# A change to a kernel

A Trainium2 kernel in raw Bass. Each change is traced through the code before it is run; then its result is given, and at the end why.

## The inputs

The reference program's inputs, by name, type and shape:

~~~text
x: float32 [6250, 512]
src: int32 [100000]
dst: int32 [100000]
L0_gnn_eps: float32 []
L0_gnn_W1: float32 [512, 1024]
L0_gnn_b1: float32 [1024]
L0_gnn_g1: float32 [1024]
L0_gnn_be1: float32 [1024]
L0_gnn_W2: float32 [1024, 512]
L0_gnn_b2: float32 [512]
L0_gnn_g2: float32 [512]
L0_gnn_be2: float32 [512]
L1_gnn_W: float32 [512, 512]
L1_gnn_b: float32 [512]
L1_gnn_gamma: float32 [512]
L1_gnn_beta: float32 [512]
~~~

## The kernel

This version passes the check below. Parts that the changes do not touch are left out, as marked.

~~~python
import concourse.bass as bass
from concourse import mybir
from contextlib import ExitStack
F32 = mybir.dt.float32
F32R = mybir.dt.float32r
BF16 = mybir.dt.bfloat16
I16 = mybir.dt.int16
I32 = mybir.dt.int32
ALU = mybir.AluOpType
ACT = mybir.ActivationFunctionType
AX = mybir.AxisListType
BN_EPS = 1e-05
LN_EPS = 1e-05
P = 128
class Shapes:
    def __init__(self, n, d, e, h):
# ... lines 17 to 19 left out
        self.PAIRS = self.TILES // 2
        self.W = 2 * self.NT
# ... lines 22 to 28 left out
        assert self.CHUNKS % self.STRIDE == 0 and e % P
# ... lines 30 to 32 left out
        assert self.CHUNKS % self.SLOTS[0] == 0
        self.SPLIT = (8, 2)
# ... lines 35 to 40 left out
    def split_places(self, layer):
        return [2 * k + 1 for k in range(self.SPLIT[layer])]
# ... lines 43 to 62 left out
class Setup:
    def __init__(self, nc, z, m, sem, at, room):
        self.nc, self.z, self.m = nc, z, m
        T, R = z.TILES, z.ROW_BLOCKS
# ... lines 67 to 69 left out
        def sb(name, shape, dt=F32, size=4):
# ... lines 71 to 74 left out
            assert at - top <= room
# ... lines 76 to 91 left out
        self.first = sb("first", [1, T + 2])
# ... lines 93 to 104 left out
        self.src_ps = [m.bank(2)[:, 0:half], m.bank(3)[:, 0:P * R - half]]
        self.dst_ps = [m.bank(4)[:, 0:half], m.bank(5)[:, 0:P * R - half]]
        self.row_ps = m.bank(0)[0:1, 0:T + 2]
        self.falls_ps, self.shift_ps = m.bank(1)[0:1, 0:1], m.bank(1)[:, 1:2]
        self.first_ps, self.weight_ps = m.bank(7)[0:T, 126:127], m.bank(7)[0:T, 127:128]
        self.vecs_ps = m.bank(7)[:, 0:m.VECS]
# ... lines 111 to 133 left out
    def sync(self, sp):
        z, m = self.z, self.m
        R = z.ROW_BLOCKS
# ... lines 137 to 145 left out
        for out, edges, after, landed in ((self.dst_rows, m.dst_d, 0, self.dst_in), (self.src_rows, m.src_d, 0, self.src_in),
                                          (self.next_rows, m.dst_d, 1, self.next_in)):
# ... lines 148 to 157 left out
    def scalar(self, act):
# ... lines 159 to 168 left out
        nc.scalar.activation(m.vecs[:], self.vecs_ps, ACT.Copy).then_inc(self.vecs_done, 1)
        act.wait_ge(self.vecs_done, 1)
    def gpsimd(self, pool):
        nc, z, m = self.nc, self.z, self.m
        T, R = z.TILES, z.ROW_BLOCKS
# ... lines 174 to 191 left out
        nc.gpsimd.sem_inc(self.waited, 1)
    def tensor(self, pe):
        nc, z, m = self.nc, self.z, self.m
        T, R = z.TILES, z.ROW_BLOCKS
# ... lines 196 to 202 left out
        for b in range(R):
            last = turn(self.dst_ps, self.dst_f, b)
        last.then_inc(self.dst_turned, 1)
        pe.wait_ge(self.compared, 1)
        for b in range(R):
            last = nc.tensor.matmul(self.row_ps, m.ones[:, 0:1], self.is_before[:, b, :], start=b == 0, stop=b == R - 1)
        last.then_inc(self.row_counted, 1)
        pe.wait_ge(self.src_made, 1)
        for b in range(1, R):
            last = turn(self.src_ps, self.src_f, b)
        last.then_inc(self.src_turned, 1)
# ... lines 214 to 224 left out
        for n, (a, b) in enumerate(((0, self.need_cut), (self.need_cut, z.CHUNKS))):
            last = nc.tensor.matmul(m.bank(4 + n)[0:1, 0:b - a], self.weight_column[:], self.at_least[:, a:b],
                                    start=True, stop=True)
        last.then_inc(self.need_summed, 1)
# ... lines 229 to 231 left out
    def vector(self, dve):
        nc, z, m = self.nc, self.z, self.m
        T, R = z.TILES, z.ROW_BLOCKS
# ... lines 235 to 239 left out
        first, flags = self.first, self.flags
# ... lines 241 to 250 left out
        nc.vector.sem_inc(self.dst_made, 1)
# ... lines 252 to 262 left out
        link(nc.vector.tensor_tensor(self.over[:], self.row_ps[:, 2:T + 2], first[:, 1:T + 1], ALU.subtract))
        nc.vector.tensor_tensor(self.weight[:], first[:, 0:T], first[:, 1:T + 1], ALU.subtract)
# ... lines 265 to 275 left out
        for out, base, more in ((m.groups, 1.0, z.ALL_GROUPS - 1.0), (m.rounds, 1.0, z.PAIRS - 1.0),
# ... lines 277 to 288 left out
        nc.vector.sem_inc(self.src_done, 1)
# ... lines 290 to 296 left out
        for n, (a, b) in enumerate(((0, self.need_cut), (self.need_cut, z.CHUNKS))):
            link(nc.vector.scalar_tensor_tensor(self.need[:, a:b], m.bank(4 + n)[0:1, 0:b - a], 2.0 - z.WINDOW,
                                                self.index[0:1, a:b], ALU.add, ALU.add))
        link(nc.vector.tensor_tensor(self.need_all[:], self.need_all[:], self.need[:], ALU.subtract))
        link(nc.vector.scalar_tensor_tensor(self.need[:], self.need_all[:], flags[:, 1:2], self.need[:], ALU.mult,
                                            ALU.add))
        for S, table in zip(z.SLOTS, m.need):
# ... lines 304 to 314 left out
        nc.vector.sem_inc(self.control_ready, 1)
def gather_phase(nc, z, m, layer):
    KM = z.KH if layer == 0 else z.KD
    OWN_PARTS = 16 * len(sprayed(z.NT))
    SPLIT = z.SPLIT[layer]
    WINDOW = z.WINDOW
    SPLIT_AT, ORDER = z.split_places(layer), z.order(layer)
    WHOLE_AT = [p for p in range(WINDOW) if p not in SPLIT_AT]
    HALVES = KM // 2
    USES = z.PAIRS * z.ALL_GROUPS
    S = z.SLOTS[layer]
# ... lines 326 to 330 left out
    assert PART <= CUT and ORDER[-1] in WHOLE_AT
# ... lines 332 to 338 left out
    with ExitStack() as ctx:
# ... lines 340 to 342 left out
        if layer == 0:
# ... lines 344 to 346 left out
            assert CUT <= z.W2_SLOTS
        else:
            ring = m.ring
        rows_hi, rows_lo = sb("rows_hi", [P, SPLIT, z.D], F32R), sb("rows_lo", [P, SPLIT, z.D], F32R)
        select = [sb(f"select{h}", [P, WINDOW - SPLIT, z.NT]) for h in range(2)]
        select_r = [sb(f"select_r{h}", [P, SPLIT, z.NT], F32R) for h in range(2)]
        local = [sb(f"local{h}", [P, WINDOW]) for h in range(2)]
        own = [sb(f"own{h}", [z.NT, z.D]) for h in range(2)]
        sums = [sb(f"sums{h}", [z.NT, z.D]) for h in range(2)]
        sumsT_hi = sb("sumsT_hi", [P, z.KD, z.W], F32R)
        sumsT_lo = sb("sumsT_lo", [P, z.KD, z.W], F32R)
        staged = m.staged[layer]
        if layer == 0:
            hidden = m.hidden
        else:
            edge_count = [sb(f"edge_count{h}", [P, 2, z.NT], BF16) for h in range(2)]
            lone = [sb(f"lone{h}", [z.NT, 1]) for h in range(2)]
        gathered = [sem(f"gathered{s}") for s in range(S)]
        landed = sem("landed")
        staged_in = two("staged_in")
        used = sem("used")
        local_done = two("local_done")
        select_done = two("select_done")
        split_hi = sem("split_hi")
        split_lo = sem("split_lo")
        split_used = sem("split_used")
        own_in = two("own_in")
        sums_done = two("sums_done")
        agg_zeroed = sem("agg_zeroed")
        counts_zeroed = sem("counts_zeroed")
        turned = sem("turned")
        hi_done = sem("hi_done")
        lo_done = sem("lo_done")
        product_done = sem("product_done")
        product_out = sem("product_out")
        out_done = sem("out_done")
        stats_done = sem("stats_done")
        last_stats = sem("last_stats")
        counted = two("counted")
        waited = sem("waited")
        ended = sem("ended")
        lone_done = sem("lone_done")
        weights_in = sem("weight_in")
        weights_hi = sem("weights_hi")
        weights_lo = sem("weights_lo")
        weight_turned = sem("weight_turned")
        w3_ps = m.banks(2, 2 + z.KD)
# ... lines 394 to 401 stand in the diff
            return blocks.rearrange("p k n -> p (k n)")
        def slot(s):
            return ring[:, s * z.D:(s + 1) * z.D]
        def within(engine, value, most, why):
            return nc.s_assert_within(engine.snap(value), 0, most, skip_runtime_bounds_check_because=why)
        def of_use(engine, i, groups, g):
            return within(engine, i * groups + g, USES - 1, "i and g count below the pairs and the groups")
        def first_chunk(engine, tile, g):
            first = engine.value_load(m.first[:, bass.ds(tile, 1)], min_val=0, max_val=z.CHUNKS - WINDOW)
            return within(engine, first + g * z.STRIDE, z.CHUNKS - WINDOW + 1, "first is 0 unless there is but one group")
        def of_chunk(engine, first, place):
            at = within(engine, (first + place) % S * z.D, (S - 1) * z.D, "a slot of the ring")
            return ring[:, bass.ds(at, z.D)]
        def tile_done(v, h):
            return 2 * PER_TILE * v + USED_START + PER_TILE * (h + 1)
        def tile_done_before(v, h):
            return 2 * PER_TILE * v + USED_START + PER_TILE * (h - 1)
        with nc.Block(name=f"gather{layer}") as block:
            @block.sync
            def _(sp):
                if layer == 0:
                    setup.sync(sp)
                    sp.wait_ge(setup.control_ready, 1)
                rounds = sp.value_load(m.rounds, min_val=1, max_val=z.PAIRS)
                def land(r, b, a, e):
                    for s in range(a, e):
                        sp.wait_ge(gathered[s], 16 * (r * (BLOCKS + (s < PART)) + b) + 16)
                        nc.sync.sem_inc(landed, 1)
                def stage(part, b):
                    a, e = STAGED[part]
                    sp.dma_start(staged[:, a:e], m.src_tab[:, bass.ds(b * S + a, e - a)]).then_inc(staged_in[part], 16)
                with sp.Fori(0, rounds) as r:
                    with sp.Fori(0, BLOCKS) as b:
                        for part in range(2):
                            land(r, b, *STAGED[part])
                            stage(part, b + 1)
                    if PART:
                        land(r, BLOCKS, 0, PART)
                        sp.wait_ge(staged_in[1], sp.snap(16 * STAGINGS * r + 16 * BLOCKS))
                        for part in range(2):
                            stage(part, 0)
                for part in range(2):
                    sp.wait_ge(staged_in[part], sp.snap(16 * STAGINGS * rounds))
                    nc.sync.sem_inc(ended, 1)
                if layer == 1:
                    groups = sp.value_load(m.groups, min_val=1, max_val=z.ALL_GROUPS)
                    sp.wait_ge(used, tile_done(groups * z.PAIRS - 1, 1))
                    nc.sync.sem_inc(ended, 1)
                    for b in range(2):
                        for out, from_ in m.loads_ahead(1, b):
                            sp.dma_start(out, from_).then_inc(m.own_ahead[1][b], 16)
            @block.gpsimd
            def _(pool):
                def gather(s):
                    nc.gpsimd.indirect_dma_start(
                        slot(s), None, table, bass.IndirectOffsetOnAxis(ap=staged[:, s:s + 1], axis=0)
                    ).then_inc(gathered[s], 16)
                def slots_of_block(r, b, most):
                    for part, (from_, to) in enumerate(STAGED):
                        if from_ >= most:
                            break
                        pool.wait_ge(staged_in[part], 16 * STAGINGS * r + 16 * b)
                        nc.gpsimd.sem_inc(waited, 1)
                        for a in range(from_, min(to, most), z.BLOCK):
                            e = min(a + z.BLOCK, to, most)
                            end = pool.value_load(m.need[layer][:, bass.ds(b * ENDS + a // z.BLOCK, 1)], min_val=0,
                                                  max_val=2 * WINDOW * z.ALL_GROUPS)
                            pool.wait_ge(used, (end + 1) // 2 + USED_START + r * (PER_TILE * 2 * z.ALL_GROUPS))
                            nc.gpsimd.sem_inc(waited, 1)
                            for s in range(a, e):
                                gather(s)
                if layer == 0:
                    setup.gpsimd(pool)
                for s in range(CUT):
                    gather(s)
                if layer == 0:
                    pool.wait_ge(setup.table_out, 16)
                    pool.wait_ge(setup.vecs_done, 1)
                    pool.wait_ge(setup.control_ready, 1)
                    nc.gpsimd.sem_inc(waited, 1)
                for s in range(CUT, S):
                    gather(s)
                rounds = pool.value_load(m.rounds, min_val=1, max_val=z.PAIRS)
                begin = pool.alloc_register(f"pool_begin{layer}")
                pool.reg_mov(begin, 1)
                with pool.Fori(0, rounds) as r:
                    with pool.Fori(pool.snap(begin, min_val=0, max_val=1), BLOCKS) as b:
                        slots_of_block(r, b, S)
                    if PART:
                        slots_of_block(r, BLOCKS, PART)
                    pool.reg_mov(begin, 0)
            @block.vector
            def _(dve):
# ... lines 495 to 500 stand in the diff
                dve.reg_mov(before, 0)
                nc.vector.memset(m.bank(1), 0.0).then_inc(agg_zeroed, 1)
                nc.vector.memset(own[1][:], 0.0).then_inc(own_in[1], OWN_PARTS)
                nc.vector.memset(sums[0][:], 0.0).then_inc(sums_done[0], 1)
                dve.wait_ge(agg_zeroed, 1)
                def low_weight(n, from_, hi, lo):
                    dve.wait_ge(weights_hi, n)
                    nc.vector.tensor_tensor(flat(lo), from_, flat(hi).bitcast(F32), ALU.subtract
                                            ).then_inc(weights_lo, 1)
                def selection(v, h, tile, first):
                    dve.wait_ge(used, tile_done_before(v, h))
                    base = m.tile_bases[:, bass.ds(tile + 1, 1)]
                    nc.vector.tensor_scalar(local[h][:, 0:WINDOW - 1], m.dst_t[:, bass.ds(first, WINDOW - 1)], base, None,
                                            ALU.subtract).then_inc(local_done[h], 1)
                    nc.vector.tensor_scalar(local[h][:, WINDOW - 1:], m.dst_t[:, bass.ds(first + (WINDOW - 1), 1)], base,
                                            m.shift[:, 0:1], ALU.subtract, ALU.add).then_inc(local_done[h], 1)
                    dve.wait_ge(local_done[h], 2 * v + 2)
                    split_local = local[h][:, 1:2 * SPLIT + 1].rearrange("p (k two) -> p k two", two=2)[:, :, 0:1]
                    nc.vector.tensor_tensor(select_r[h][:], m.column_ps[:, None, :].broadcast_to([P, SPLIT, z.NT]),
                                            split_local.broadcast_to([P, SPLIT, z.NT]), ALU.is_equal
                                            ).then_inc(select_done[h], 1)
                    whole_local = local[h][:, 0:2 * SPLIT].rearrange("p (k two) -> p k two", two=2)[:, :, 0:1]
                    nc.vector.tensor_tensor(select[h][:, 0:SPLIT, :], m.column_ps[:, None, :].broadcast_to([P, SPLIT, z.NT]),
                                            whole_local.broadcast_to([P, SPLIT, z.NT]), ALU.is_equal)
                    rest = WINDOW - 2 * SPLIT
                    nc.vector.tensor_tensor(select[h][:, SPLIT:, :], m.column_ps[:, None, :].broadcast_to([P, rest, z.NT]),
                                            local[h][:, 2 * SPLIT:, None].broadcast_to([P, rest, z.NT]), ALU.is_equal
                                            ).then_inc(select_done[h], 1)
                    if layer == 1:
                        dve.wait_ge(select_done[h], 2 * v + 2)
                        with nc.allow_low_precision(reason="counts up to WINDOW are exact in bfloat16"):
                            nc.vector.tensor_reduce(edge_count[h][:, 0, :],
                                                    select_r[h][:].bitcast(F32).rearrange("p k n -> p n k"),
                                                    AX.X, ALU.add)
                            nc.vector.tensor_reduce(edge_count[h][:, 1, :], select[h][:].rearrange("p k n -> p n k"),
                                                    AX.X, ALU.add).then_inc(counted[h], 1)
# ... lines 537 to 544 stand in the diff
                    dve.wait_ge(turned, reads + (2 if h == 0 else 1))
                    if layer == 0:
                        weight = m.self_weight[0:z.NT, :]
                    else:
                        nc.vector.tensor_scalar(lone[h][:], count_ps[0:z.NT, bass.ds(tile, 1)], 0.0, None,
                                                ALU.is_equal).then_inc(lone_done, 1)
                        dve.wait_ge(lone_done, 2 * reads + (2 if h == 0 else 1))
                        weight = lone[h][:]
                    nc.vector.scalar_tensor_tensor(sums[h][:], own[h][:], weight, m.bank(h)[0:z.NT, :], ALU.mult,
                                                   ALU.add).then_inc(sums_done[h], 1)
                def low_part(job):
                    dve.wait_ge(product_done, HALVES * job + 1)
                    for b in range(2):
                        dve.wait_ge(hi_done, 2 * job + b + 1)
                        half = slice(b * z.KD // 2, (b + 1) * z.KD // 2)
                        nc.vector.tensor_tensor(
                            sumsT_lo[:, half, :], turn_ps[:, b, 0:z.W * z.KD // 2].rearrange("p (k n) -> p k n", n=z.W),
                            sumsT_hi[:, half, :].bitcast(F32), ALU.subtract).then_inc(lo_done, 1)
                def statistics(job, pair, a, b):
                    for k in range(a, b):
                        dve.wait_ge(out_done, KM * job + k + 1)
                        from_ = hidden[:, k, :] if layer == 0 else m.h3T[:, k, bass.ds(pair * z.W, z.W)]
                        last = nc.vector.bn_stats(stats[:, k, bass.ds(pair * 6, 6)], from_)
                    return last
                if layer == 1:
                    nc.vector.tensor_copy(m.column_ps, m.column[:, 0:z.NT]).then_inc(agg_zeroed, 1)
                    dve.wait_ge(agg_zeroed, 2)
                    low_weight(1, flat(w3_ps), m.w3_hi[:], m.w3_lo[:])
                selection(0, 0, 0, first_chunk(dve, 0, 0))
                if layer == 0:
                    dve.wait_ge(weights_hi, 1)
                    for n in range(W_PARTS):
                        at = slice(n * z.D, (n + 1) * z.D)
                        nc.vector.tensor_tensor(flat(m.w1_lo[:])[:, at], m.weight_in[:, at],
                                                flat(m.w1_hi[:])[:, at].bitcast(F32), ALU.subtract).then_inc(weights_lo, 1)
                else:
                    dve.wait_ge(counts_zeroed, 1)
                with dve.Fori(0, z.PAIRS) as i:
                    with dve.Fori(0, groups) as g:
                        v = of_use(dve, i, groups, g)
                        pair = dve.snap(before, min_val=0, max_val=z.PAIRS - 1)
                        first = [first_chunk(dve, tiles(i, h), g) for h in range(2)]
                        read_sums(v, tiles(pair, 1), 1)
                        low_rows(v, 0, first[0], 0, 2)
                        low_part(v)
                        low_rows(v, 0, first[0], 2, 5)
                        selection(v, 1, tiles(i, 1), first[1])
                        low_rows(v, 0, first[0], 5, SPLIT)
                        read_sums(v, tiles(i, 0), 0)
                        low_rows(v, 1, first[1], 0, 4)
                        next_pair = within(dve, (v + 1) // groups, z.PAIRS, "v counts below pairs times groups")
                        selection(v + 1, 0, tiles(next_pair, 0),
                                  first_chunk(dve, tiles(next_pair, 0), dve.snap((v + 1) % groups)))
                        low_rows(v, 1, first[1], 4, 6)
                        statistics(v, pair, 0, KM // 2)
                        low_rows(v, 1, first[1], 6, SPLIT)
                        statistics(v, pair, KM // 2, KM).then_inc(stats_done, 1)
                        dve.reg_mov(before, i)
                uses = dve.snap(groups * z.PAIRS)
                read_sums(uses, tiles(z.PAIRS - 1, 1), 1)
                low_part(uses)
                if layer == 0:
                    low_weight(2, m.weight_in[:], m.w2_hi[:], m.w2_lo[:])
                for k in range(KM):
                    statistics(uses, z.PAIRS - 1, k, k + 1).then_inc(last_stats, 1)
                    if k:
                        dve.wait_ge(last_stats, k)
                        nc.vector.bn_aggr(bn_tmp[:, k - 1, 0:2], stats[:, k - 1, :])
                dve.wait_ge(last_stats, KM)
                nc.vector.bn_aggr(bn_tmp[:, KM - 1, 0:2], stats[:, KM - 1, :])
            @block.tensor
            def _(pe):
                nc.tensor.sem_inc(used, USED_START)
                nc.tensor.sem_inc(split_used, SPLIT)
                nc.tensor.sem_inc(turned, 1)
                nc.tensor.sem_inc(product_done, 1)
                if layer == 0:
                    setup.tensor(pe)
                groups = pe.value_load(m.groups, min_val=1, max_val=z.ALL_GROUPS)
                per_pair = pe.value_load(m.per_pair, min_val=0, max_val=z.CHUNKS)
                last_place = pe.value_load(m.last_place, min_val=WINDOW - 2, max_val=WINDOW - 1)
                def agg(h):
                    return m.bank(h)[0:z.NT, :]
                def clear(i, h):
                    pe.wait_ge(sums_done[h], i * groups + 1)
                    nc.tensor.matmul(agg(h)[:, 0:1], m.zeros[:, 0:z.NT], m.ones[:, 0:1],
                                     start=True, stop=False, skip_group_check=True)
                def scatter(i, v, g, tile, h):
                    tile_use = pe.snap(2 * v + h)
                    first = first_chunk(pe, tile, g)
                    begin = pe.snap(i * per_pair + first + 1)
                    pe.wait_ge(sums_done[h], v + 1)
                    pe.wait_ge(select_done[h], 2 * v + 2)
# ... lines 638 to 644 stand in the diff
                                high.then_inc(used, 1)
                            nc.tensor.matmul(agg(h), select_r[h][:, k, :], rows_lo[:, k, :], start=False,
                                             stop=False, skip_group_check=True).then_inc(split_used, 1)
                        else:
                            if n + 1 == WINDOW and layer == 1:
                                pe.wait_ge(counted[h], v + 1)
                                for c in range(2):
                                    nc.tensor.matmul(count_ps[0:z.NT, bass.ds(tile, 1)], edge_count[h][:, c, :],
                                                     m.ones[:, 0:1], start=False, stop=c == 1, skip_group_check=True)
                            place = last_place if p + 1 == WINDOW else p
                            pe.wait_ge(landed, begin + place)
                            whole = nc.tensor.matmul(agg(h), select[h][:, WHOLE_AT.index(p), :], of_chunk(pe, first, place),
                                                     start=False, stop=n + 1 == WINDOW, skip_group_check=True)
                            if n % 2:
                                whole.then_inc(used, 1)
                        if n + 1 in PRODUCT_AT[h]:
                            product(v, PRODUCT_AT[h][n + 1])
                def turn(job):
                    pe.wait_ge(lo_done, 2 * job + 1)
                    for h in range(2):
                        pe.wait_ge(sums_done[h], job + 1)
                    for k in range(z.KD):
                        for h in range(2):
                            at = (k % (z.KD // 2)) * z.W + h * z.NT
# ... lines 669 to 681 stand in the diff
                            last = nc.tensor.matmul(out, w[:, k, o * P:(o + 1) * P], s[:, k, :], start=n == 0,
                                                    stop=n == len(parts) - 1)
                    last.then_inc(product_done, 1)
                if layer == 1:
                    pe.wait_ge(weights_in, 16 * z.KD)
                    for k in range(z.KD):
                        for o in range(z.KD):
                            last = nc.tensor.transpose(m.bank(2 + k)[:, o * P:(o + 1) * P],
                                                       w3_in[:, o * z.D + k * P:o * z.D + (k + 1) * P], m.ident[:])
                    last.then_inc(weight_turned, 1)
                    pe.wait_ge(weights_lo, 1)
                    nc.tensor.matmul(count_ps[0:z.NT, 0:z.TILES], m.zeros[:, 0:z.NT], m.ones[:],
                                     start=True, stop=False, skip_group_check=True).then_inc(counts_zeroed, 1)
                with pe.Fori(0, z.PAIRS) as i:
                    clear(i, 0)
                    clear(i, 1)
                    with pe.Fori(0, groups) as g:
                        v = of_use(pe, i, groups, g)
                        turn(v)
                        scatter(i, v, g, tiles(i, 0), 0)
                        scatter(i, v, g, tiles(i, 1), 1)
# ... lines 703 to 712 stand in the diff
                    act.wait_ge(setup.weight_in, 16 * z.KD)
                    nc.scalar.activation(flat(m.w1_hi[:]), m.weight_in[:], ACT.Copy).then_inc(weights_hi, 1)
                    act.wait_ge(setup.control_ready, 1)
                groups = act.value_load(m.groups, min_val=1, max_val=z.ALL_GROUPS)
                per_pair = act.value_load(m.per_pair, min_val=0, max_val=z.CHUNKS)
                before = act.alloc_register(f"act_before{layer}")
                act.reg_mov(before, 0)
                def load_own(v, tile, h):
                    act.wait_ge(sums_done[h], v + 1)
                    for a, b in sprayed(z.NT):
                        act.dma_start(own[h][a:b, :], table[bass.ds(tile * z.NT + a, b - a), :]).then_inc(own_in[h], 16)
                def high_part(job):
                    act.wait_ge(turned, job + 2)
                    act.wait_ge(product_done, HALVES * job + 1)
                    for b in range(2):
                        nc.scalar.activation(
                            sumsT_hi[:, b * z.KD // 2:(b + 1) * z.KD // 2, :],
                            turn_ps[:, b, 0:z.W * z.KD // 2].rearrange("p (k n) -> p k n", n=z.W),
                            ACT.Copy).then_inc(hi_done, 1)
# ... lines 732 to 747 stand in the diff
                        else:
                            nc.scalar.activation(m.h3T[:, o, bass.ds(pair * z.W, z.W)], from_, ACT.Relu,
# ... lines 750 to 756 stand in the diff
                    act.wait_ge(weights_lo, W_PARTS)
                    for k in range(z.KH):
                        act.dma_start(m.weight_in[:, k * z.D:(k + 1) * z.D], m.w2_d[k * P:(k + 1) * P, :]
                                      ).then_inc(weights_in, 16)
                else:
                    for k in range(z.KD):
                        act.dma_start(w3_in[:, k * z.D:(k + 1) * z.D], m.w3_d[k * P:(k + 1) * P, :]
                                      ).then_inc(weights_in, 16)
                    act.wait_ge(weight_turned, 1)
                    nc.scalar.activation(flat(m.w3_hi[:]), flat(w3_ps), ACT.Copy).then_inc(weights_hi, 1)
                with act.Fori(0, z.PAIRS) as i:
                    with act.Fori(0, groups) as g:
                        v = of_use(act, i, groups, g)
                        pair = act.snap(before, min_val=0, max_val=z.PAIRS - 1)
                        first = [first_chunk(act, tiles(i, h), g) for h in range(2)]
                        high_rows(i, v, 0, first[0], 0, 2)
                        high_part(v)
                        load_own(v, tiles(i, 0), 0)
                        load_own(v, tiles(i, 1), 1)
                        high_rows(i, v, 0, first[0], 2, 6)
                        read_product(v, pair, 0)
                        high_rows(i, v, 0, first[0], 6, SPLIT)
                        high_rows(i, v, 1, first[1], 0, 2)
                        read_product(v, pair, 1)
                        if layer == 0:
                            high_rows(i, v, 1, first[1], 2, 5)
                            read_product(v, pair, 2)
                            high_rows(i, v, 1, first[1], 5, SPLIT)
                            read_product(v, pair, 3)
                        act.reg_mov(before, i)
                uses = act.snap(groups * z.PAIRS)
                if layer == 0:
                    act.wait_ge(weights_in, 16 * z.KH)
                    act.wait_ge(used, tile_done(uses - 1, 0))
# ... lines 791 to 797 stand in the diff
        dve.wait_ge(act_sem, 1)
        nc.vector.reciprocal(scale[:], tmp[:, :, 2]).then_inc(dve_sem, 1)
        dve.wait_ge(dve_sem, 2)
        nc.vector.tensor_tensor(scale[:], scale[:], gamma, ALU.mult).then_inc(dve_sem, 1)
        dve.wait_ge(dve_sem, 3)
        nc.vector.tensor_tensor(bias[:], tmp[:, :, 0], scale[:], ALU.mult).then_inc(dve_sem, 1)
        dve.wait_ge(dve_sem, 4)
        nc.vector.tensor_tensor(bias[:], beta, bias[:], ALU.subtract).then_inc(dve_sem, 1)
    if act is not None:
        act.wait_ge(dve_sem, 1)
        nc.scalar.activation(tmp[:, :, 2], tmp[:, :, 1], ACT.Sqrt, bias=m.bn_eps[:, 0:1]).then_inc(act_sem, 1)
        act.wait_ge(dve_sem, 5)
def hidden_phase(nc, z, m):
    KK = z.KH // 2
    UNITS = 1 + z.PAIRS // 2
    assert z.PAIRS % 4 == 1 and z.KD == 4
    with ExitStack() as ctx:
        sb = lambda name, shape, dt=F32: ctx.enter_context(nc.sbuf_tensor(name, shape, dt))
        sem = PhaseSemaphores(nc, ctx, "hidden")
        two = lambda name: [sem(f"{name}{f}") for f in range(2)]
        act_f = [sb(f"act_f{f}", [P, 2, KK, z.W]) for f in range(2)]
        act_hi = [sb(f"act_hi{f}", [P, 2, KK, z.W], F32R) for f in range(2)]
        act_lo = [sb(f"act_lo{f}", [P, 2, KK, z.W], F32R) for f in range(2)]
        scale, bias = sb("scale1", [P, z.KH]), sb("bias1", [P, z.KH])
        loaded = two("loaded")
        rectified = two("rectified")
        hi_done = two("hi_done")
        lo_done = two("lo_done")
        used = sem("used")
        product_done = sem("product_done")
        out_done = sem("out_done")
        product_out = two("product_out")
        stats_done = sem("stats_done")
        bn_dve, bn_act = sem("bn_dve"), sem("bn_act")
        def out_ps(b, o, pairs):
            return m.bank(4 * b + o)[:, 0:pairs * z.W]
        def columns(u):
            return bass.ds((2 * u - 2) * z.W, 2 * z.W)
        last_columns = slice((z.PAIRS - 1) * z.W, z.PAIRS * z.W)
        with nc.Block(name="hidden") as block:
            @block.sync
            def _(sp):
                def load(u, f):
                    sp.dma_start(act_f[f][:].rearrange("p a k n -> p a (k n)"),
                                 m.hidden_d[bass.ds((2 * u - 2) * P, 2 * P), f * KK * z.W:(f + 1) * KK * z.W]
# ... lines 843 to 847 left out
                for b in range(2):
                    for out, from_ in m.loads_ahead(0, b):
                        sp.dma_start(out, from_).then_inc(m.own_ahead[0][b], 16)
# ... lines 851 to 855 left out
            def _(act):
                nc.scalar.sem_inc(product_out[0], 1)
                nc.scalar.sem_inc(product_out[1], 1)
                batch_norm_constants(nc, z, m, bn_dve, bn_act, None, act, m.g1, m.be1, scale, bias, z.KH, m.bn_tmp1)
                def rectify(u, f):
                    act.wait_ge(loaded[f], 16 * u)
                    for k in range(KK):
                        last = nc.scalar.activation(act_f[f][:, :, k, :], act_f[f][:, :, k, :], ACT.Relu,
                                                    scale=scale[:, f * KK + k:f * KK + k + 1],
                                                    bias=bias[:, f * KK + k:f * KK + k + 1])
                    last.then_inc(rectified[f], 1)
                def high_part(u, f):
# ... lines 868 to 872 left out
                    nc.scalar.activation(act_hi[f][:], act_f[f][:], ACT.Copy).then_inc(hi_done[f], 1)
                def first(f):
                    for k in range(KK):
                        last = nc.scalar.activation(m.hidden[:, f * KK + k, :], m.hidden[:, f * KK + k, :], ACT.Relu,
                                                    scale=scale[:, f * KK + k:f * KK + k + 1],
                                                    bias=bias[:, f * KK + k:f * KK + k + 1])
                    last.then_inc(rectified[f], 1)
                    act.wait_ge(rectified[f], 1)
                    nc.scalar.activation(act_hi[f][:, 0, :, :], m.hidden[:, f * KK:(f + 1) * KK, :], ACT.Copy
                                         ).then_inc(hi_done[f], 1)
                def read_out(u, b, pairs, to):
# ... lines 884 to 888 left out
                    nc.scalar.sem_inc(product_out[b], 1)
# ... lines 890 to 905 left out
            def _(dve):
                batch_norm_constants(nc, z, m, bn_dve, bn_act, dve, None, m.g1, m.be1, scale, bias, z.KH, m.bn_tmp1)
                def low_part(u, f):
                    dve.wait_ge(hi_done[f], u + 1)
                    nc.vector.tensor_tensor(act_lo[f][:], act_f[f][:], act_hi[f][:].bitcast(F32), ALU.subtract
                                            ).then_inc(lo_done[f], 1)
                def first(f):
                    dve.wait_ge(hi_done[f], 1)
                    nc.vector.tensor_tensor(act_lo[f][:, 0, :, :], m.hidden[:, f * KK:(f + 1) * KK, :],
                                            act_hi[f][:, 0, :, :].bitcast(F32), ALU.subtract).then_inc(lo_done[f], 1)
                def statistics(u, o):
                    dve.wait_ge(out_done, z.KD * u + o + 1)
                    for a in range(2):
                        pair = 2 * u - 2 + a
                        last = nc.vector.bn_stats(m.stats2[:, o, bass.ds(pair * 6, 6)],
                                                  m.h2T[:, o, bass.ds(pair * z.W, z.W)])
                    return last
# ... lines 923 to 925 left out
                for o in range(z.KD):
                    dve.wait_ge(out_done, o + 1)
                    nc.vector.bn_stats(m.stats2[:, o, (z.PAIRS - 1) * 6:], m.h2T[:, o, last_columns])
# ... lines 929 to 942 left out
            def _(pe):
                def half(u, b, f, pairs):
                    pe.wait_ge(lo_done[f], u + 1)
                    for o in range(z.KD):
# ... lines 947 to 949 left out
                        for k in range(KK):
                            for part, (w, s) in enumerate(((m.w2_hi, act_hi[f]), (m.w2_hi, act_lo[f]), (m.w2_lo, act_hi[f]))):
                                last = nc.tensor.matmul(
# ... lines 953 to 955 left out
                        if f == 1:
                            last.then_inc(product_done, 1)
                    return last
                def unit(u, b, n, pairs):
                    pe.wait_ge(product_out[b], n + 1)
# ... lines 961 to 966 left out
def rows_phase(nc, z, m, layer):
# ... lines 968 to 971 left out
    U = z.STEP_TILES
    STEPS = z.TILES // U
    SW = U * z.NT
    PARTS = 16 * len(sprayed(z.NT))
    BANKS = 8
    N_ACT = U - 2
    LAST = STEPS - 1
    assert STEPS >= 4 and z.D % 2 == 0
    with ExitStack() as ctx:
# ... lines 981 to 992 left out
        both = [sb(f"both{b}", [z.NT, U]) for b in range(2)]
# ... lines 994 to 1016 left out
        with nc.Block(name=f"rows{layer}") as block:
            @block.sync
            def _(sp):
# ... lines 1020 to 1022 left out
                def store(i, tiles):
# ... lines 1024 to 1026 left out
                for i in range(STEPS):
# ... lines 1028 to 1030 left out
                    if 1 <= i:
                        sp.wait_ge(norm_act, N_ACT * i)
                        sp.wait_ge(norm_pool, i)
                        store(i - 1, slice(0, U))
                sp.wait_ge(norm_dve, 1)
                store(LAST, slice(0, U - 2))
                sp.wait_ge(norm_act, N_ACT * LAST + 1)
                sp.wait_ge(norm_pool, LAST + 1)
                store(LAST, slice(U - 2, U))
# ... lines 1040 to 1042 left out
            def _(act):
                batch_norm_constants(nc, z, m, bn_dve, bn_act, None, act, gamma, beta, scale, bias, z.KD, tmp)
                def features(i, tiles=slice(0, U)):
                    from_ = featT[:, :, i * SW:(i + 1) * SW].rearrange("p k (n u) -> p k u n", u=U)
                    for k in range(z.KD):
                        last = nc.scalar.activation(normed[i % 2][:, k, tiles, :], from_[:, k, tiles, :],
                                                    ACT.Relu if layer == 0 else ACT.Identity,
                                                    scale=scale[:, k:k + 1], bias=bias[:, k:k + 1])
                    last.then_inc(normed_done, 1)
# ... lines 1052 to 1076 left out
            def _(pool):
# ... lines 1078 to 1082 left out
                def moments(i):
# ... lines 1084 to 1087 left out
                    nc.gpsimd.sem_inc(waited, 1)
                    nc.gpsimd.tensor_tensor(both[b][:], six[b][:, :, 1], six[b][:, :, 4], ALU.add)
                    link(nc.gpsimd.tensor_tensor(apart[:], six[b][:, :, 1], six[b][:, :, 4], ALU.subtract))
# ... lines 1091 to 1094 left out
                def norms(i, tiles):
# ... lines 1096 to 1098 left out
                    nc.gpsimd.sem_inc(waited, 1)
                    for u in tiles:
                        last = nc.gpsimd.tensor_scalar(done[i % 2][:, u, :], y[i % 3][:, u, :], inverse[i % 2][:, u:u + 1],
                                                       offset[i % 2][:, u:u + 1], ALU.mult, ALU.add)
                    last.then_inc(norm_pool, 1)
# ... lines 1104 to 1108 left out
            def _(pe):
                for i in range(STEPS):
                    for u in range(U):
# ... lines 1112 to 1115 left out
                        for k in range(z.KD):
                            last = nc.tensor.transpose(m.bank(n % BANKS)[0:z.NT, k * P:(k + 1) * P],
                                                       normed[i % 2][:, k, u, :], m.ident[:])
                        last.then_inc(turned, 1)
            @block.vector
            def _(dve):
# ... lines 1122 to 1136 left out
                def sums(i, u):
                    n = i * U + u
                    dve.wait_ge(turned, n + 1)
                    nc.vector.scalar_tensor_tensor(y[i % 3][:, u, :], own[i % 2][:, u, :], times,
                                                   m.bank(n % BANKS)[0:z.NT, 0:z.D], ALU.mult, ALU.add).then_inc(y_done, 1)
# ... lines 1142 to 1144 left out
                def mean_variance(i, u):
                    dve.wait_ge(six_done, i * U + u + 1)
                    last = nc.vector.bn_aggr(mean_var[:, u, :], six[i % 2][:, u, :])
                    if u == U - 1:
                        last.then_inc(aggr_done, 1)
# ... lines 1150 to 1171 left out
                for u in range(U - 2):
                    last = nc.vector.tensor_scalar(done[LAST % 2][:, u, :], y[LAST % 3][:, u, :],
                                                   inverse[LAST % 2][:, u:u + 1], offset[LAST % 2][:, u:u + 1],
                                                   ALU.mult, ALU.add)
                last.then_inc(norm_dve, 1)
class Memory:
    pass
def gnn_kernel(nc, x, src, dst, eps, w1, b1, g1, be1, w2, b2, g2, be2, w3, b3, g3, be3, out):
# ... lines 1180 to 1184 left out
    m.hidden_d = nc.dram_tensor("hidden_d", (z.PAIRS * P, z.KH * z.W), F32, kind="Internal").ap()
    m.x1_d = nc.dram_tensor("x1_d", (z.N, z.D), F32, kind="Internal").ap()
    with ExitStack() as ctx:
        def sb(name, shape, dt=F32, side="left", scope=ctx):
            return scope.enter_context(nc.sbuf_tensor(name, shape, dt, side=side))
        psum = ctx.enter_context(nc.psum_tensor("psum", [P, 8, 512], F32))
        m.hidden_stored = nc.alloc_semaphore("hidden_stored")
        m.bank = lambda b: psum[:, b, :]
        m.banks = lambda a, b: psum[:, a:b, :]
# ... lines 1194 to 1197 left out
        m.first = sb("first", [1, z.TILES + 1], I32)
# ... lines 1199 to 1219 left out
        of_layer0 = sb("of_layer0", [P, z.KH * z.W + z.KH * z.PAIRS * 6], scope=features)
        m.hidden = of_layer0[:, 0:z.KH * z.W].rearrange("p (k n) -> p k n", n=z.W)
        m.stats1 = of_layer0[:, z.KH * z.W:].rearrange("p (k n) -> p k n", n=z.PAIRS * 6)
        with ExitStack() as second:
            half = z.KH * z.D * 4
            assert 2 * half == z.W2_SLOTS * z.D * 4
# ... lines 1226 to 1234 left out
            m.stats2 = sb("stats2", [P, z.KD, z.PAIRS * 6], scope=second)
# ... lines 1236 to 1244 left out
        with ExitStack() as third:
            m.w3_hi = sb("w3_hi", [P, z.KD, z.D], F32R, scope=third)
            m.w3_lo = sb("w3_lo", [P, z.KD, z.D], F32R, scope=third)
            m.stats3 = sb("stats3", [P, z.KD, z.PAIRS * 6], scope=third)
# ... lines 1249 to 1266 left out
~~~

## The check

Each version is built for the chip and then run in the instruction-level simulator with its race detector on. The run must end, and the outputs must be finite and agree with the reference within bounds. A version can fail by a data race, a semaphore race, a deadlock, NaN or inf, wrong values, a read of memory that it has not written, or a refusal by the build. The simulator fills memory that was never written with NaN and refuses most reads of bytes that still belong to an earlier tile.

## Change 1, to the kernel above

~~~diff
--- before.py
+++ after.py
@@ -394,8 +394,13 @@
         if layer == 1:
             w3_in = m.h3T[:, 0, 0:z.KD * z.D]
         turn_ps = m.banks(2, 4)
-        prod_ps = m.banks(4, 6)
         count_ps = m.bank(7)
+        high_ps = [m.bank(5), m.bank(7)]
+        AHEAD = 2 if layer == 0 else 0
+        assert SPLIT % 2 == 0
+        PRODUCT_BANKS = 1 if layer == 0 else 2
+        def prod_ps(b, last):
+            return m.bank(4 if b % 2 == 0 or layer == 0 and not last else 0 if layer == 0 else 5)
         def tiles(i, h):
             return 2 * i + h
         def flat(blocks):
@@ -495,6 +500,8 @@
                 nc.vector.sem_inc(lo_done, 1)
                 nc.vector.sem_inc(stats_done, 1)
                 if layer == 0:
+                    nc.vector.sem_inc(split_lo, AHEAD)
+                if layer == 0:
                     setup.vector(dve)
                 groups = dve.value_load(m.groups, min_val=1, max_val=z.ALL_GROUPS)
                 before = dve.alloc_register(f"dve_before{layer}")
@@ -537,8 +544,9 @@
                 def low_rows(v, h, first, a, b):
                     for k in range(min(a, SPLIT), min(b, SPLIT)):
                         dve.wait_ge(split_hi, SPLIT * (2 * v + h) + k + 1)
-                        nc.vector.tensor_tensor(rows_lo[:, k, :], of_chunk(dve, first, SPLIT_AT[k]),
-                                                rows_hi[:, k, :].bitcast(F32), ALU.subtract).then_inc(split_lo, 1)
+                        high = high_ps[k % 2] if layer == 0 else rows_hi[:, k, :].bitcast(F32)
+                        nc.vector.tensor_tensor(rows_lo[:, k, :], of_chunk(dve, first, SPLIT_AT[k]), high, ALU.subtract
+                                                ).then_inc(split_lo, 1)
                 def read_sums(reads, tile, h):
                     dve.wait_ge(own_in[h], OWN_PARTS * reads + OWN_PARTS)
                     dve.wait_ge(used, tile_done(reads, 0) if h == 0 else tile_done_before(reads, 1))
@@ -638,7 +646,7 @@
                     for n, p in enumerate(ORDER):
                         if p in SPLIT_AT:
                             k = SPLIT_AT.index(p)
-                            pe.wait_ge(split_lo, SPLIT * tile_use + k + 1)
+                            pe.wait_ge(split_lo, SPLIT * tile_use + k + 1 + AHEAD)
                             high = nc.tensor.matmul(agg(h), select_r[h][:, k, :], rows_hi[:, k, :], start=False,
                                                     stop=False, skip_group_check=True)
                             if n % 2:
@@ -669,13 +677,13 @@
                             last = nc.tensor.transpose(turn_ps[:, k // (z.KD // 2), at:at + z.NT],
                                                        sums[h][:, k * P:(k + 1) * P], m.ident[0:z.NT, 0:z.NT])
                     last.then_inc(turned, 1)
-                def product(job, b):
+                def product(job, b, final=False):
                     if b == 0:
                         pe.wait_ge(lo_done, 2 * job + 3)
                         pe.wait_ge(weights_lo, W_PARTS)
-                    pe.wait_ge(product_out, HALVES * job + b + 1)
+                    pe.wait_ge(product_out, HALVES * job + b + (1 if layer == 1 or b == 0 or not final else 0))
                     for o in (2 * b, 2 * b + 1):
-                        out = prod_ps[:, b % 2, (o % 2) * z.W:(o % 2 + 1) * z.W]
+                        out = prod_ps(b, final)[:, (o % 2) * z.W:(o % 2 + 1) * z.W]
                         parts = [(w, s, k) for k in range(z.KD)
                                  for w, s in ((w_hi, sumsT_hi), (w_hi, sumsT_lo), (w_lo, sumsT_hi))]
                         for n, (w, s, k) in enumerate(parts):
@@ -703,10 +711,10 @@
                 uses = pe.snap(groups * z.PAIRS)
                 turn(uses)
                 for b in range(HALVES):
-                    product(uses, b)
+                    product(uses, b, final=True)
             @block.scalar
             def _(act):
-                nc.scalar.sem_inc(product_out, 2)
+                nc.scalar.sem_inc(product_out, PRODUCT_BANKS)
                 if layer == 0:
                     nc.scalar.sem_inc(m.hidden_stored, 16)
                     setup.scalar(act)
@@ -732,16 +740,21 @@
                 def high_rows(i, v, h, first, a, b):
                     for k in range(min(a, SPLIT), min(b, SPLIT)):
                         act.wait_ge(split_used, SPLIT * (2 * v + h) + k + 1)
+                        if layer == 0:
+                            act.wait_ge(split_lo, SPLIT * (2 * v + h) + k + 1)
                         act.wait_ge(landed, i * per_pair + first + (SPLIT_AT[k] + 1))
-                        nc.scalar.activation(rows_hi[:, k, :], of_chunk(act, first, SPLIT_AT[k]), ACT.Copy
-                                             ).then_inc(split_hi, 1)
-                def read_product(job, pair, b, store=True):
+                        high = nc.scalar.activation(rows_hi[:, k, :], of_chunk(act, first, SPLIT_AT[k]), ACT.Copy)
+                        if layer == 0:
+                            high = nc.scalar.activation(high_ps[k % 2].bitcast(F32R), of_chunk(act, first, SPLIT_AT[k]),
+                                                        ACT.Copy)
+                        high.then_inc(split_hi, 1)
+                def read_product(job, pair, b, last=False):
                     if layer == 0 and b == 0:
                         act.wait_ge(m.hidden_stored, 16 * job + 16)
                         act.wait_ge(stats_done, job + 1)
                     act.wait_ge(product_done, HALVES * job + b + 2)
                     for o in (2 * b, 2 * b + 1):
-                        from_ = prod_ps[:, b % 2, (o % 2) * z.W:(o % 2 + 1) * z.W]
+                        from_ = prod_ps(b, last)[:, (o % 2) * z.W:(o % 2 + 1) * z.W]
                         if layer == 0:
                             nc.scalar.activation(hidden[:, o, :], from_, ACT.Identity,
                                                  bias=m.b1[:, o:o + 1]).then_inc(out_done, 1)
@@ -750,7 +763,7 @@
                                                  bias=m.b3[:, o:o + 1]).then_inc(out_done, 1)
                     act.wait_ge(out_done, KM * job + 2 * b + 2)
                     nc.scalar.sem_inc(product_out, 1)
-                    if layer == 0 and b == HALVES - 1 and store:
+                    if layer == 0 and b == HALVES - 1 and not last:
                         act.dma_start(m.hidden_d[bass.ds(pair * P, P), :], hidden.rearrange("p k n -> p (k n)")
                                       ).then_inc(m.hidden_stored, 16)
                 if layer == 0:
@@ -791,7 +804,7 @@
                     nc.scalar.activation(flat(m.w2_hi[:]), m.weight_in[:], ACT.Copy).then_inc(weights_hi, 1)
                 high_part(uses)
                 for b in range(HALVES):
-                    read_product(uses, z.PAIRS - 1, b, store=False)
+                    read_product(uses, z.PAIRS - 1, b, last=True)
 def batch_norm_constants(nc, z, m, dve_sem, act_sem, dve, act, gamma, beta, scale, bias, blocks, tmp):
     if dve is not None:
         nc.vector.sem_inc(dve_sem, 1)
~~~

### Trace

1. Hunks in order.
- Hunk 1: `prod_ps` becomes a function over banks 4, 5 and 0. New names are `high_ps` (banks 5 and 7), `AHEAD` (2 in layer 0, else 0) and `PRODUCT_BANKS` (1 or 2).
- Hunk 2: in layer 0 DVE adds 2 to `split_lo` at its start.
- Hunk 3: `low_rows` reads `high_ps[k % 2]` in layer 0 instead of `rows_hi`.
- Hunk 4: PE's `split_lo` wait grows by `AHEAD`.
- Hunk 5: `product` takes `final`, with a changed `product_out` threshold and output bank.
- Hunk 6: the tail passes `final=True`, and ACT's starting `product_out` is `PRODUCT_BANKS`.
- Hunk 7: ACT waits on `split_lo`, writes a second copy to PSUM, and increments `split_hi` after that copy; `store` becomes `last`.
- Hunks 8 and 9: the store condition and the tail call follow the renaming.

2. Bank choice. `4 if b % 2 == 0 or layer == 0 and not last else 0 if layer == 0 else 5` gives: layer 0 inside the loop, always 4; layer 0 tail, 4, 0, 4, 0; layer 1, 4 and 5 as before. Writer and reader pass the same flag: `product(uses, b, final=True)` and `read_product(..., last=True)`. The slice `(o % 2) * z.W` loses only the index that chose the bank.

3. Does one bank get overwritten before it is read? In layer 0, `read_product` runs b = 0 to 3, so HALVES is 4. `product_out` starts at 1. Product number n = 4·job + b waits for n + 1, which means n reads finished, so every earlier read is over. For job 0, b = 0 needs 1 and passes at once; b = 1 needs 2, after read 0. Each read waits `out_done` before `nc.scalar.sem_inc(product_out, 1)`, so the increment follows completion.

4. The tail, with J = 4·uses. Product 0 needs J + 1: all earlier reads. Product 1 needs `HALVES * job + b` = J + 1 and writes bank 0. Product 2 needs J + 2: read 0 done, bank 4 free. Product 3 needs J + 3: read 1 done, bank 0 free. ACT reads bank 4 while PE writes bank 0, so those two do not collide.

5. Is bank 0 idle then? Its last DVE reader is `read_sums(v, tiles(i, 0), 0)` at v = uses − 1. `turn(uses)` waits `sums_done[0] >= uses + 1`; that semaphore starts at 1 from the memset and gains one per read on completion, so the wait covers all of them. DVE's tail `read_sums(uses, ..., 1)` reads bank 1. PE's own last scatter into bank 0 is earlier in its queue, and the PSUM page of the Trainium skill has matmul writes land in issue order. A `start=True` clears bits only; both o groups in a bank are sequential and the first is finished.

6. The `split_lo` ledger. Let t = 8(2v + h) + k. ACT waits for t + 1, which after the 2 in advance means t − 1 low rows, so low t − 2 is done. For t = 0 and 1, thresholds 1 and 2 are met by the start value. For t = 2, low 0 must be over, and bank 5 was its bank. Across the tile edge, t = 8 uses k = 0, bank 5, previously t = 6, k = 6: same parity, since SPLIT is 8. PE waits t + 3, exactly low t done. Both the start and later increments come from DVE. In layer 1 AHEAD is 0, leaving both waits unchanged.

7. Does DVE read PSUM after it is written? It waits `split_hi >= t + 1`, raised by `high.then_inc(split_hi, 1)` on the PSUM copy, the second of two ACT instructions. The first copy, into `rows_hi`, has no increment of its own; ScalarE's queue is strict FIFO as the PSUM page of the Trainium skill states. FIFO alone is issue order; the same-engine pair writes different memories, and the printed `rectify` passes with the increment on the last activation of several. PE's read of `rows_hi` comes after `split_hi` and then low t, a full DVE instruction later.

8. Is the ring slot held long enough for ACT's second read? PE's high matmul, whose completion a later `used` increment covers, waits low t, which waits the second ACT copy. Yes.

9. Legality. The output is a 4-byte dtype at a bank start, [128, 512] by KD = 4, one 2 KiB bank, which ScalarE may write. `low_rows` now has one PSUM input and one SBUF input; the skill allows one from PSUM. The bytes were written as F32R and are read as F32, the same meaning as the former bitcast. The matmul operand is still the F32R `rows_hi`.

10. Who else owns banks 5 and 7 in layer 0? `count_ps` is touched only in layer 1. `m.column_ps` is placed in a left-out line; layer 1 writes it and reads it while PE writes bank 7 and products fill 4 and 5, so banks 4, 5 and 7 would collide there. Setup uses bank 7 for `vecs_ps`, which ACT itself reads and waits on, and `first_ps`; bank 5 holds `dst_ps` and the need sums. ACT passes `act.wait_ge(setup.control_ready, 1)` before any `high_rows`, and control follows the need tables computed from those sums. The final lines before that increment are left out.

11. Can the tighter waits form a cycle? ACT highs 2 to 5 of tile 0 need lows 0 to 3; DVE reaches them after `low_part(v)`, which needs `high_part` and earlier products only. Read 0 then needs product 0. Product 1 needs read 0, with nothing later behind it. Read 1 comes after highs 6, 7 and tile 1's 0, 1: these need lows 4 to 7 and PE's use of tile 0's k = 0, 1; `selection(v, 1)` waits only for the previous use's tile. Read 2 comes after tile 1's highs 2 to 4, needing lows 0 to 2, which follow `read_sums(v, tiles(i, 0), 0)` and so the whole of tile 0's scatter. Hence product 3, which now waits read 2, must sit in tile 1.

12. `PRODUCT_AT` is in left-out lines. ACT's order (read 0 in tile 0's rows, read 1 after two rows of tile 1, reads 2 and 3 later) fits two products per tile. Then tile 1: highs 5, 6, 7 need lows 3, 4, 5, all before `statistics(v, pair, 0, KM // 2)`, which needs reads 0 and 1 only. Low 6 and 7 follow that. In the next use, high 0 needs low 6 and high 1 needs low 7, both ahead of the second statistics call, which needs reads 2 and 3 already issued by ACT. No cycle appears.

13. Middle use, v = 1, h = 0, k = 0: t = 16. ACT needs `split_used` 17 (8 at start plus 9 consumed, t = 8 done) and `split_lo` 17 (low 14 done). DVE needs `split_hi` 17, PE needs `split_lo` 19. Consistent.

14. Weighing. No fault is found on the printed lines. The riskiest new access is ACT's write to `high_ps[k % 2]` against DVE's read two rows back, closed by `act.wait_ge(split_lo, SPLIT * (2 * v + h) + k + 1)`; the second is bank 0 in the tail, closed by `pe.wait_ge(sums_done[h], job + 1)`. What remains is a deadlock through the unseen `PRODUCT_AT`. The forecast is a pass.

Verdict before the run: it passes the check (chance of passing: 82 in 100).

### Result

The version passed the check.

## Why change 1 passed

A near version failed with a data race:

~~~text
PsumBankConflict: PSUM bank conflict (core 0): DVE READ(psum) and the earlier PE WRITE(psum) both use PSUM bank 0, partitions 0-31, and nothing orders them: the earlier instruction is PE instruction #108 and engine DVE is only synchronized with PE instructions through #88.
Prior Instruction I-1776 :  PE Matmult out=[dt.float32@psum_set+250:[[4096, 128], [1, 250]]] in=[dt.float32r@sumsT_lo_0_set+500:[[1000, 128], [1, 250]], dt.float32r@w1_hi_set+2432:[[4096, 128], [1, 128]]] start_tensor_calc=False stop_tensor_calc=False tile_size=(128, 128) tile_position=(0, 0) 
[cut]
~~~

From that version to this one:

~~~diff
--- before.py
+++ after.py
@@ -678,11 +678,11 @@
                                                        sums[h][:, k * P:(k + 1) * P], m.ident[0:z.NT, 0:z.NT])
                     last.then_inc(turned, 1)
-                def product(job, b, last=False):
+                def product(job, b, final=False):
                     if b == 0:
                         pe.wait_ge(lo_done, 2 * job + 3)
                         pe.wait_ge(weights_lo, W_PARTS)
-                    pe.wait_ge(product_out, HALVES * job + b + (1 if layer == 1 or b == 0 or not last else 0))
+                    pe.wait_ge(product_out, HALVES * job + b + (1 if layer == 1 or b == 0 or not final else 0))
                     for o in (2 * b, 2 * b + 1):
-                        out = prod_ps(b, last)[:, (o % 2) * z.W:(o % 2 + 1) * z.W]
+                        out = prod_ps(b, final)[:, (o % 2) * z.W:(o % 2 + 1) * z.W]
                         parts = [(w, s, k) for k in range(z.KD)
                                  for w, s in ((w_hi, sumsT_hi), (w_hi, sumsT_lo), (w_lo, sumsT_hi))]
@@ -712,5 +712,5 @@
                 turn(uses)
                 for b in range(HALVES):
-                    product(uses, b, last=True)
+                    product(uses, b, final=True)
             @block.scalar
             def _(act):
~~~

The tightest place is the bank choice in `product`. `prod_ps(b, final)` is called once per `o`, and the same loop binds `last = nc.tensor.matmul(...)`. Because the flag is called `final`, it keeps its value, so inside the loop every layer 0 product goes to bank 4. A product uses bank 0 only in the tail, behind `pe.wait_ge(sums_done[h], job + 1)`.

The near version called the parameter `last`. After the first `o`, `last` held a matmul instruction, which is truthy. For odd b and the second `o`, `prod_ps(b, last)` then returned bank 0 during the loop. The message fits: the PE write is a matmul from `w1_hi` into `psum_set+250`, bank 0, the second block of width `z.W` (250). The DVE side is likely `read_sums` of `m.bank(h)` with h = 0; the cut message does not name it.

In this version the tail's bank 0 writes come after the last `read_sums` of bank 0, and the weakened `product_out` wait still holds product 2 for read 0 and product 3 for read 1.

The deciding rule comes from the code (rebinding of a Python name). That two engines must not meet unordered in one bank is stated by the message and by the PSUM page of the Trainium skill.

The trace in hindsight. The forecast was right. Steps 4 and 5 close the tail's bank 0 correctly. Step 2 says "Writer and reader pass the same flag" but never tests whether `last = nc.tensor.matmul` rebinds that flag between the two `o` trips; here `final` escapes it.

Step 11 is false in "DVE reaches them after `low_part(v)`" for lows 0 to 3: `low_rows(v, 0, first[0], 0, 2)` stands before `low_part(v)`, so only lows 2 and 3 come after. No cycle follows. Step 6 is loose in "both waits" for layer 1: ACT's `split_lo` wait stands under `if layer == 0`, so only PE's wait exists there, and that one is unchanged.

Step 10 infers which banks `m.column_ps` cannot be in, and step 12 what `PRODUCT_AT` holds; the lines that set them are left out. The passing run settles the deadlock doubt for the checker; a chip run is not run.

To carry over. When a helper gains a flag that picks a PSUM bank, check that no assignment in its body, such as `last = ...` in a loop, rebinds that name before a later use; then check that each bank it can pick is free at that point.
